# Graph attention, linear attention and mixture-of-experts layer over 6250 nodes

A Trainium2 kernel in raw Bass, and a series of changes to it. Each change is traced through the code, then its result is given.

The kernel gives each engine one instruction block and orders the blocks by semaphores alone. The vector engine computes norms, sorts the edge keys and adds up edge messages; the scalar engine evaluates the table functions and copies PSUM; the tensor engine transposes and multiplies; Pool adds, gathers and seeds residuals; the sync engine issues most plain loads and the stores. Most long loops go through `run`, which peels a head, repeats an unrolled body and finishes the rest, with buffers chosen by `i % unroll`. One-off scalar results are counted on `s_aonce`, one-off tensor results on `s_once`, vector steps on `s_step`, and the expert phase on `s_pd`, `s_pa` and `s_pp`. With N = 6250 there are T = 49 row tiles of 128, taken as NS = 7 supertiles of TS = 7.

## The inputs

The reference program's inputs, by name, type and shape:

~~~text
x: float32 [6250, 256]
src: int32 [206250]
dst: int32 [206250]
L0_gnn_W: float32 [256, 64]
L0_gnn_Wl: float32 [4, 64]
L0_gnn_Wr: float32 [4, 64]
L0_gnn_b: float32 [64]
L0_mix_t: float32 [4]
L0_mix_w_qkv: float32 [256, 384]
L0_mix_mem_kv: float32 [2, 4, 32, 4]
L0_mix_w_out: float32 [128, 256]
L0_mix_b_out: float32 [256]
L0_mix_g_out: float32 [256]
L0_mix_g_pre: float32 [256]
L0_ffn_router_w: float32 [8, 256]
L0_ffn_w1: float32 [8, 256, 256]
L0_ffn_b1: float32 [8, 256]
L0_ffn_w2: float32 [8, 256, 256]
L0_ffn_b2: float32 [8, 256]
~~~

## The kernel

This version passes the check below. Parts that the changes do not touch are left out, as marked.

~~~python
import concourse.bass as bass
from concourse import mybir
from contextlib import ExitStack
ALU = mybir.AluOpType
ACT = mybir.ActivationFunctionType
AX = mybir.AxisListType
F32 = mybir.dt.float32
I32 = mybir.dt.int32
U32 = mybir.dt.uint32
P = 128
LN_EPS = 1e-5
TINY = 1e-12
ROW_BITS = 7
NODE_BITS = 13
PAD_NODE = (1 << NODE_BITS) - 1
KEY_BASE = 0x20000000
def make_plan(levels):
    plan = []
    for k in range(1, ROW_BITS + 1):
        plan += [("plain", "A", k, j) for j in range(k - 1, -1, -1)]
    for k in range(ROW_BITS + 1, levels + 1):
        plan.append(("enter", "B", k, k - 1))
# ... lines 23 to 68 left out
def run(eng, n, unroll, head, body):
    end = head + (n - head) // unroll * unroll
    for i in range(head):
        body(i, i % unroll)
    if end > head:
        with eng.Fori(0, (end - head) // unroll) as turn:
            for u in range(unroll):
                body(turn * unroll + (head + u), (head + u) % unroll)
    for i in range(end, n):
        body(i, i % unroll)
def after(eng, sem, i, lag, per=1):
    if isinstance(i, int) and i < lag:
        return
    eng.wait_ge(sem, (i - lag + 1) * per)
def bcast(ap, axis, n):
    v = ap.unsqueeze(axis)
    shape = list(v.shape)
    shape[axis] = n
    return v.broadcast_to(shape)
def gps_layer(nc, x, src, dst, W, Wl, Wr, gnn_b, w_qkv, mem_kv, w_out, b_out, g_out, g_pre,
              router_w, w1, b1, w2, b2, out):
    N, D = x.shape
    E = src.shape[0]
    HD, C = Wl.shape
    _, MH, MD, MEM = mem_kv.shape
    HID = MH * MD
    NE, _, F = w1.shape
    T = -(-N // P)
    TAIL = N - (T - 1) * P
    SCALE = float(MD) ** -0.5
    KC = D // P
    TS = 7
    NS = T // TS
    HALFT = TS * P // 2
    assert T == TS * NS and HID == P and D == HD * C and F == D
    BLK = P * P
    NB = -(-E // BLK)
    LEVELS = (NB * BLK - 1).bit_length()
    assert NB == 13 and LEVELS == 18 and N <= PAD_NODE
    FULL = (NB - 1) * BLK
    ROWS = (E - FULL) // P
    REST = E - FULL - ROWS * P
    HALVES = ((0, 8), (8, NB))
    GT = 4
    GE = GT * P
    RING = 4
    NG = -(-((E + T * (GE - 1)) // GE) // RING) * RING
    GW = C + HD
    RW = D + HD
# ... lines 118 to 120 left out
    table_d = nc.dram_tensor("gather_table", (T * P, GW), F32).ap()
    sorted_d = nc.dram_tensor("sorted_edges", (NB * BLK * 2,), F32).ap()
    groups_d = nc.dram_tensor("group_table", (P * GT, 2), I32).ap()
    bases_d = nc.dram_tensor("group_bases", (P * GT,), F32).ap()
    with ExitStack() as ctx:
        def sb(name, shape, dt=F32):
            return ctx.enter_context(nc.sbuf_tensor(name, shape, dt))
        def sem(name):
            return ctx.enter_context(nc.semaphore(name))
        ps = ctx.enter_context(nc.psum_tensor("ps", [P, 8, 512], F32))
# ... lines 131 to 150 left out
        A_Q, A_TB = 0, T * HID
        A_E = A_TB + T * GW
        A_K = A_E + 2 * n_sort
        A_END1 = A_K + 3 * n_sort
        A_W1, A_W2 = 0, NE * KC * F
        A_Y = A_W2 + NE * KC * D
        A_H = A_Y + 2 * KC * TS * P
        A_X = A_H + 2 * KC * TS * P
        A_END2 = A_X + 2 * TS * D
        A_G = A_Y
# ... lines 161 to 181 left out
        CQ = GW + HD
# ... lines 183 to 236 left out
        turned = ps[:, 0:4, :].rearrange("p a (b m) -> p (a b) m", m=P)[:, 0:NB, :]
        s_const = sem("s_const")
        s_pad = sem("s_pad")
        s_w = sem("s_w")
        s_xl = sem("s_xl")
        s_edges = sem("s_edges")
        s_step = sem("s_step")
        s_once = sem("s_once")
        s_aonce = sem("s_aonce")
        s_xn = sem("s_xn")
        s_xTp = sem("s_xTp")
# ... lines 248 to 250 left out
        s_kv = sem("s_kv")
        s_base = sem("s_base")
        s_tab = sem("s_tab")
        s_ksub = sem("s_ksub")
        s_kexp = sem("s_kexp")
        s_qTp = sem("s_qTp")
        s_qT = sem("s_qT")
        s_mixp = sem("s_mixp")
        s_arow = sem("s_arow")
        s_afin = sem("s_afin")
        s_key = sem("s_key")
        s_cnt = sem("s_cnt")
        s_turned = sem("s_turned")
        s_right = sem("s_right")
        s_gtd = sem("s_gtd")
        s_row = sem("s_row")
        s_srt = sem("s_srt")
        s_zero = sem("s_zero")
        s_kd = [sem(f"s_kd{i}") for i in range(RING)]
        s_gat = [sem(f"s_gat{i}") for i in range(RING)]
        s_loc = sem("s_loc")
# ... lines 272 to 294 left out
        def sl(i, n=1):
            return slice(i, i + n) if isinstance(i, int) else bass.ds(i, n)
        NW = 16
        PD = ["den", "rden", "avg", "bias", "neg", "elu", "x2", "stats", "mv", "rstd", "nmr", "lmax", "lsub", "lsum",
              "lrec", "prob", "top", "topi", "topf", "psum", "pmax", "prec", "w", "eq1", "c1", "eq2", "c2", "comb"] + [f"b2{u}" for u in range(4)]
        PA = ["eexp", "sd", "y"] + [f"yT{t}" for t in range(TS)] + ["lexp", "cTa", "cTb"]
        PP = [f"yTp{t}" for t in range(TS)] + ["logits", "cTpa", "cTpb"] + [f"b2p{u}" for u in range(4)]
        def count(names, st, name):
            return st * len(names) + names.index(name) + 1
        UNITS = [(0, 2), (2, 4), (4, 6), (6, 7)]
        NU = len(UNITS)
# ... lines 306 to 310 left out
        def _(dve):
            n = [0]
            def step(ins, name=None):
                ins.then_inc(s_step, 1)
                n[0] += 1
                if name:
                    at[name] = n[0]
                dve.wait_ge(s_step, n[0])
            dve.wait_ge(s_const, 4)
            step(dve.memset(eps_t[:, :], LN_EPS))
            step(dve.memset(ctxm[:, :], 0.0))
# ... lines 322 to 338 left out
            dve.wait_ge(s_once, 2)
            step(dve.tensor_copy(wcat[:, :, C:CQ], ps[:, 5, 0:KC * 2 * HD].rearrange("p (k h) -> p k h", k=KC)), "wcat")
            dve.wait_ge(s_xl, 16 * 5)
            for t in range(T):
                ins = dve.bn_stats(stats[:, t, :], base[:, t, :])
            step(ins)
            for t in range(T):
                ins = dve.bn_aggr(mv[:, t, :], stats[:, t, :])
            step(ins, "mv")
            dve.wait_ge(s_aonce, 1)
            step(dve.reciprocal(rstd[:, :], tmpT[:, :]))
            step(dve.scalar_tensor_tensor(out=nmr[:, :], in0=mv[:, :, 0], scalar=-1.0, in1=rstd[:, :], op0=ALU.mult, op1=ALU.mult), "nmr")
            step(dve.tensor_tensor(tmpT[:, :], mv[:, :, 1], rstd[:, :], ALU.mult))
            step(dve.tensor_tensor(tmpT[:, :], tmpT[:, :], rstd[:, :], ALU.mult), "norm2")
            dve.wait_ge(s_aonce, 2)
            step(dve.tensor_scalar(tmpT[:, :], tmpT[:, :], TINY, None, ALU.max))
            step(dve.reciprocal(rsc[:, :], tmpT[:, :]))
            step(dve.tensor_scalar(rsc[:, :], rsc[:, :], float(D) ** 0.5, None, ALU.mult), "rsc")
            def copy_xT(i, u):
                dve.wait_ge(s_xTp, i + 1)
                after(dve, s_proj, i, 2)
                dve.tensor_copy(xnT[u][:, :, :], ps[:, 4 + u, 0:D].rearrange("p (k n) -> p k n", k=KC)).then_inc(s_xT, 1)
            def store_q(i, u):
                dve.wait_ge(s_proj, i + 1)
# ... lines 363 to 371 left out
            dve.wait_ge(s_kv, T)
            dve.wait_ge(s_q, T)
            step(dve.tensor_reduce(kmaxp[:, :], kv[:, 0:T - 1, 0:HID].rearrange("p t c -> p c t"), AX.X, ALU.max))
            step(dve.tensor_tensor(kmaxp[0:TAIL, :], kmaxp[0:TAIL, :], kv[0:TAIL, T - 1, 0:HID], ALU.max), "kmaxp")
            dve.wait_ge(s_once, 3)
            step(dve.tensor_reduce(kmx[:, 0:1], ps[:, 0, 0:P], AX.X, ALU.max))
            step(dve.tensor_reduce(kmx[:, 1:2], mk_t[:, 0, :], AX.X, ALU.max))
            step(dve.tensor_tensor(kmx[:, 0:1], kmx[:, 0:1], kmx[:, 1:2], ALU.max))
            step(dve.tensor_scalar(kmx[:, 2:3], kmx[:, 0:1], -1.0, None, ALU.mult), "nkmx")
            dve.wait_ge(s_base, T)
            step(dve.tensor_scalar(kdiag[:, :], ident[:, :], kmx[:, 0:1], None, ALU.mult), "kdiag")
            dve.wait_ge(s_once, 4)
            step(dve.tensor_copy(kmaxb[:, :], ps[:, 1, 0:P]))
            for c in range(NS):
                kc = kv[:, TS * c:TS * c + TS, 0:HID]
                dve.tensor_tensor(kc, kc, bcast(kmaxb[:, :], 1, TS), ALU.subtract).then_inc(s_ksub, 1)
            q4 = q_all[:, :, :].rearrange("p t (h d) -> p (t h) d", h=MH)
            step(dve.tensor_reduce(qst[:, 0, :], q4, AX.X, ALU.max))
            step(dve.tensor_tensor(q4, q4, bcast(qst[:, 0, :], 2, MD), ALU.subtract), "qsub")
            dve.wait_ge(s_aonce, 4)
            step(dve.tensor_reduce(qst[:, 0, :], q4, AX.X, ALU.add))
            step(dve.reciprocal(qst[:, 1, :], qst[:, 0, :]))
            step(dve.tensor_tensor(q4, q4, bcast(qst[:, 1, :], 2, MD), ALU.mult), "q")
            dve.wait_ge(s_once, 5)
            step(dve.tensor_copy(memT[:, :, :], ps[0:MEM, 2, 0:2 * P].rearrange("p (a n) -> p a n", a=2)), "memT")
            dve.wait_ge(s_once, 6)
            for h in range(MH):
                r = slice(h * MD, h * MD + MD)
                ins = dve.tensor_scalar(ctxm[r, r], ps[r, 3, r], SCALE, None, ALU.mult)
# ... lines 401 to 407 left out
            run(dve, T, 2, 2, att_row)
            dve.wait_ge(s_arow, T)
            for t in range(T):
                if t:
                    dve.wait_ge(s_step, n[0])
                ins = dve.tensor_tensor_reduce(sq[:, :], att[:, t, :], att[:, t, :], 1.0, 0.0, ALU.mult, ALU.add, ss[:, t:t + 1])
                ins.then_inc(s_step, 1)
                n[0] += 1
            at["ss"] = n[0]
            dve.wait_ge(s_aonce, 5)
            step(dve.tensor_scalar(ss[:, :], ss[:, :], TINY, None, ALU.max))
            step(dve.reciprocal(tmpT[:, :], ss[:, :]))
            step(dve.tensor_scalar(tmpT[:, :], tmpT[:, :], float(D) ** 0.5, None, ALU.mult))
            def scale_row(i, u):
                dve.scalar_tensor_tensor(out=att[:, sl(i), :], in0=att[:, sl(i), :], scalar=tmpT[:, sl(i)],
                                         in1=rows_b[:, 1:2, :], op0=ALU.mult, op1=ALU.mult).then_inc(s_afin, 1)
            run(dve, T, 7, 0, scale_row)
            dve.wait_ge(s_afin, T)
            dve.wait_ge(s_base, T)
            step(dve.tensor_tensor(base[:, :, :], base[:, :, :], att, ALU.add), "att")
            dve.wait_ge(s_edges, 96)
            step(dve.tensor_scalar(right.bitcast(I32), src_i, NODE_BITS, KEY_BASE, ALU.logical_shift_left, ALU.bitwise_or))
            dve.tensor_tensor(keys[0].bitcast(I32), right.bitcast(I32), dst_i, ALU.bitwise_or).then_inc(s_key, 1)
            m, cur, done, entries = 1, 0, [1, 1], 0
            for kind, side, k, j in plan:
                a, b = keys[cur], keys[1 - cur]
                if (k, j) == (ROW_BITS, ROW_BITS - 1):
# ... lines 435 to 438 left out
                    a, b = b, a
                if kind == "plain" and j >= 2 * ROW_BITS:
                    dve.wait_ge(s_key, m)
                    reads, lone = outer(a, 1 << (j - 2 * ROW_BITS), NB)
# ... lines 443 to 496 left out
            before = gsel[:, :, :]
            step(dve.tensor_tensor(before, bcast(gtab[:, 2, :], 1, GT), bcast(gidx[:, :], 2, T), ALU.is_le))
            step(dve.tensor_reduce(gsum[:, 0, :], before, AX.X, ALU.add))
            step(dve.tensor_tensor(before, before, bcast(gtab[:, 1, :], 1, GT), ALU.mult))
            step(dve.tensor_reduce(gsum[:, 1, :], before, AX.X, ALU.add))
            step(dve.tensor_tensor(before, bcast(gtab[:, 2, :], 1, GT), bcast(gidx[:, :], 2, T), ALU.is_le))
            step(dve.tensor_tensor(before, before, bcast(gtab[:, 0, :], 1, GT), ALU.mult))
            step(dve.tensor_reduce(gsum[:, 2, :], before, AX.X, ALU.add))
            step(dve.tensor_tensor(gidx[:, :], gidx[:, :], gsum[:, 1, :], ALU.subtract))
            step(dve.scalar_tensor_tensor(out=gsum[:, 2, :], in0=gidx[:, :], scalar=float(GE), in1=gsum[:, 2, :], op0=ALU.mult, op1=ALU.add))
            step(dve.tensor_scalar(gsum[:, 2, :], gsum[:, 2, :], float(E), 2.0, ALU.min, ALU.mult))
            step(dve.tensor_scalar(gsum[:, 0, :], gsum[:, 0, :], float(T - 1), None, ALU.min))
            step(dve.tensor_copy(gout[:, :, 0], gsum[:, 2, :]))
            step(dve.tensor_copy(gout[:, :, 1], gsum[:, 0, :]))
            step(dve.tensor_scalar(gsum[:, 3, :], gsum[:, 0, :], float(P), None, ALU.mult), "groups")
            dve.wait_ge(s_key, m)
            dve.wait_ge(s_cnt, T)
            res, tmp = keys[cur], keys[1 - cur]
            step(dve.tensor_scalar(tmp.bitcast(I32), res.bitcast(I32), NODE_BITS, PAD_NODE, ALU.logical_shift_right, ALU.bitwise_and))
            step(dve.tensor_scalar(pair[:, :, :, 1].bitcast(I32), res.bitcast(I32), PAD_NODE, None, ALU.bitwise_and))
            step(dve.tensor_copy(pair[:, :, :, 0], tmp.bitcast(I32)), "pair")
            dve.wait_ge(s_zero, 1)
            dve.wait_ge(s_row, 32)
            def logits(g, u):
                par = u % 2
                dve.wait_ge(s_el, g + 1)
# ... lines 523 to 530 left out
            def one_hot(g, u):
# ... lines 532 to 535 left out
                dve.wait_ge(s_loc, g + 1)
                dve.tensor_tensor(hot[par][:, :, :], bcast(lane[:, :], 1, GT), bcast(loc[par][:, :], 2, P), ALU.is_equal).then_inc(s_hot, 1)
            def weigh(g, u):
                par = u % 2
                dve.wait_ge(s_e, g + 1)
                e4 = bcast(wx[par][:, :, D:RW], 3, C)
                x4 = bcast(gat[u][:, :, 0:C], 2, HD)
                dve.tensor_tensor(wx[par][:, :, 0:D].rearrange("p c (h d) -> p c h d", h=HD), x4, e4, ALU.mult).then_inc(s_wx, 1)
            def add_up(g, par):
                dve.wait_ge(s_agg, g + 1)
                after(dve, s_acc, g, 1)
                b = dve.value_load(trow[0:1, sl(g * 2 + 1)], min_val=0, max_val=T - 1)
                dve.tensor_tensor(acc[:, bass.ds(b, 1), :], ps[:, 4 + par:5 + par, 0:RW], acc[:, bass.ds(b, 1), :], ALU.add).then_inc(s_acc, 1)
# ... lines 549 to 554 left out
                    weigh(g - 1, (u - 1) % RING)
                if not (first and g < 2):
                    add_up(g - 2, u % 2)
            run(dve, NG, RING, RING, group)
            logits(NG - 1, RING - 1)
            weigh(NG - 1, RING - 1)
            add_up(NG - 2, 0)
            add_up(NG - 1, 1)
            dve.wait_ge(s_acc, NG)
            def did(ins, st, name, plain=False):
                ins.then_inc(s_pd, 1)
                dve.wait_ge(s_pd, count(PD, st, name))
                if plain:
                    dve.sem_inc(s_carry, 1)
            def prepare(st, par, e):
                accs = acc[:, sl(st * TS, TS), :]
                rows = base[:, sl(st * TS, TS), :]
                m4 = mid.rearrange("p t (h d) -> p t h d", h=HD)
                dn = [den[:, k_, :].rearrange("p (t h) -> p t h", t=TS) for k_ in range(2)]
                r = [rt[:, k_, :].rearrange("p (t e) -> p t e", t=TS) for k_ in range(6)]
                lg = ps[:, 6, 0:TS * NE].rearrange("p (t e) -> p t e", t=TS)
                if e == 0:
                    did(dve.tensor_scalar(dn[0], accs[:, :, D:RW], TINY, None, ALU.max), st, "den")
                    did(dve.reciprocal(dn[1], dn[0]), st, "rden")
                    after(dve, s_yin, st, 1)
                    did(dve.tensor_tensor(m4, accs[:, :, 0:D].rearrange("p t (h d) -> p t h d", h=HD), bcast(dn[1], 3, C), ALU.mult), st, "avg")
                if e == 1:
                    m3 = mid.rearrange("p t (h d) -> p (t h) d", h=HD)
                    did(dve.tensor_tensor(m3, m3, bcast(gnnb_t[:, :], 1, TS * HD), ALU.add), st, "bias")
                    did(dve.tensor_scalar(low, mid, 0.0, None, ALU.min), st, "neg")
                    dve.wait_ge(s_pa, count(PA, st, "eexp"))
                    did(dve.scalar_tensor_tensor(out=mid, in0=mid, scalar=0.0, in1=low, op0=ALU.max, op1=ALU.add), st, "elu")
                    did(dve.scalar_tensor_tensor(out=rows, in0=mid, scalar=-1.0, in1=rows, op0=ALU.add, op1=ALU.add), st, "x2")
                if e == 2:
                    for t in range(TS):
                        ins = dve.bn_stats(st2[:, t, :], base[:, sl(st * TS + t), :])
                    did(ins, st, "stats", True)
                    for t in range(TS):
                        ins = dve.bn_aggr(mv2[:, t, :], st2[:, t, :])
                    did(ins, st, "mv")
                    dve.wait_ge(s_pa, count(PA, st, "sd"))
                    did(dve.reciprocal(ln2[:, 1, :], ln2[:, 0, :]), st, "rstd")
                    did(dve.scalar_tensor_tensor(out=ln2[:, 2, :], in0=mv2[:, :, 0], scalar=-1.0, in1=ln2[:, 1, :], op0=ALU.mult, op1=ALU.mult), st, "nmr")
                if e == 5:
                    dve.wait_ge(s_pp, count(PP, st, "logits"))
                    did(dve.tensor_reduce(rs[:, 0, :], lg, AX.X, ALU.max), st, "lmax")
                    did(dve.tensor_tensor(r[0], lg, bcast(rs[:, 0, :], 2, NE), ALU.subtract), st, "lsub")
                if e == 6:
                    dve.wait_ge(s_pa, count(PA, st, "lexp"))
                    did(dve.tensor_reduce(rs[:, 1, :], r[1], AX.X, ALU.add), st, "lsum")
                    did(dve.reciprocal(rs[:, 2, :], rs[:, 1, :]), st, "lrec")
                    did(dve.tensor_tensor(r[2], r[1], bcast(rs[:, 2, :], 2, NE), ALU.mult), st, "prob", True)
                    for t in range(TS):
                        ins = dve.max(top[:, t, :], r[2][:, t, :])
                    did(ins, st, "top", True)
                    for t in range(TS):
                        ins = dve.max_index(topi[:, t, :], top[:, t, :], r[2][:, t, :])
                    did(ins, st, "topi")
                    did(dve.tensor_copy(topf[:, :, 0:2], topi[:, :, 0:2]), st, "topf")
                    did(dve.tensor_tensor(rs[:, 3, :], top[:, :, 0], top[:, :, 1], ALU.add), st, "psum")
                    did(dve.tensor_scalar(rs[:, 3, :], rs[:, 3, :], TINY, None, ALU.max), st, "pmax")
                    did(dve.reciprocal(rs[:, 0, :], rs[:, 3, :]), st, "prec")
                    did(dve.tensor_tensor(top[:, :, 2:4], top[:, :, 0:2], bcast(rs[:, 0, :], 2, 2), ALU.mult), st, "w")
                    for c, (q0, q1) in enumerate((("eq1", "c1"), ("eq2", "c2"))):
                        did(dve.tensor_tensor(r[3 + c], bcast(lane[:, 0:NE], 1, TS), topf[:, :, c:c + 1].broadcast_to([P, TS, NE]), ALU.is_equal), st, q0)
                        did(dve.tensor_tensor(r[3 + c], r[3 + c], top[:, :, 2 + c:3 + c].broadcast_to([P, TS, NE]), ALU.mult), st, q1)
                    did(dve.tensor_tensor(comb[par][:, :, :], r[3], r[4], ALU.add), st, "comb")
                if e == 7:
                    dve.wait_ge(s_yin, st + 1)
                    for u, (t0, t1) in enumerate(UNITS):
                        dve.wait_ge(s_pp, count(PP, st, f"b2p{u}"))
                        tok = base[:, sl(st * TS + t0, t1 - t0), :]
                        did(dve.tensor_tensor(tok, ps[:, 6 + u % 2, 0:(t1 - t0) * D].rearrange("p (t c) -> p t c", c=D),
                                              tok, ALU.add), st, f"b2{u}")
            def gather_in(st, par, e, u):
# ... lines 630 to 638 left out
                ins.then_inc(s_moe, 1)
            def supertile(st, par, last=False):
                for e in range(NE):
                    if not last:
                        prepare(st + 1, 1 - par, e)
                    for u in range(NU):
                        gather_in(st, par, e, u)
# ... lines 646 to 650 left out
        def _(pe):
            pe.wait_ge(s_const, 4)
            pe.wait_ge(s_w, 16 * NW)
            small = ps[:, 4, :]
# ... lines 655 to 664 left out
            pe.transpose(small[:, o:o + KC], gpre_r[:, :], ident[0:KC, 0:KC]).then_inc(s_once, 1)
            pe.wait_ge(s_step, at["small"])
            for k in range(KC):
                ins = pe.matmul(ps[:, 5, k * 2 * HD:(k + 1) * 2 * HD], wT[:, k, :], wlrT[:, :], start=True, stop=True)
            ins.then_inc(s_once, 1)
            pe.wait_ge(s_step, at["wcat"])
            def turn_x(i, u):
                pe.wait_ge(s_xn, i + 1)
# ... lines 673 to 683 left out
                turn_x(i, u)
                if not (isinstance(i, int) and i == 0):
                    project(i - 1, 1 - u)
            run(pe, T, 2, 4, tile)
            project(T - 1, (T - 1) % 2)
            pe.wait_ge(s_step, at["kmaxp"])
            pe.transpose(ps[:, 0, 0:P], kmaxp[:, :], ident[:, :]).then_inc(s_once, 1)
            pe.wait_ge(s_step, at["kdiag"])
            pe.matmul(ps[:, 1, 0:P], ones[:, :], kdiag[:, :], start=True, stop=True).then_inc(s_once, 1)
            pe.wait_ge(s_aonce, 3)
            pe.transpose(ps[0:MEM, 2, 0:P], mexp[:, :], ident[:, :])
            pe.transpose(ps[0:MEM, 2, P:2 * P], mk_t[:, 1, :], ident[:, :]).then_inc(s_once, 1)
            for t in range(T):
                if t % TS == 0:
                    pe.wait_ge(s_kexp, t // TS + 1)
                r = slice(0, P if t < T - 1 else TAIL)
                pe.matmul(ps[:, 3, 0:HID], kv[r, t, HID:2 * HID], kv[r, t, 0:HID], start=(t == 0), stop=False)
                pe.matmul(ps[:, 4, 0:1], kv[r, t, 0:HID], ones[r, 0:1], start=(t == 0), stop=False)
            pe.wait_ge(s_step, at["memT"])
            pe.matmul(ps[:, 3, 0:HID], memT[:, 1, :], memT[:, 0, :], start=False, stop=True)
            pe.matmul(ps[:, 4, 0:1], memT[:, 0, :], ones[0:MEM, 0:1], start=False, stop=True).then_inc(s_once, 1)
            pe.wait_ge(s_step, at["ctxm"])
            pe.matmul(ps[:, 5, 0:D], ctxm[:, :], wout_s[:, :], start=True, stop=True).then_inc(s_once, 1)
            pe.wait_ge(s_step, at["mixw"])
            pe.wait_ge(s_step, at["q"])
            def turn_q(i, u):
                after(pe, s_qT, i, 2)
                pe.transpose(ps[:, 6 + u:7 + u, 0:P], q_all[:, i, :] if isinstance(i, int) else q_all[:, sl(i), :], ident[:, :]).then_inc(s_qTp, 1)
            def mix(i, u):
                pe.wait_ge(s_qT, i + 1)
                after(pe, s_arow, i, 2)
                pe.matmul(ps[:, u, 0:D], qT[u], mixw[:, :], start=True, stop=True).then_inc(s_mixp, 1)
            for t in range(T):
                turn_q(t, t % 2)
                if t:
                    mix(t - 1, (t - 1) % 2)
            mix(T - 1, (T - 1) % 2)
            for i, (_, side, k, j) in enters:
                done, cur = at[plan[i - 1]]
                for h, part in enumerate(HALVES):
                    pe.wait_ge(s_key, done[h])
                    for t in range(*part):
                        ins = pe.transpose(turned[:, t, :], keys[cur][:, t, :], ident[:, :])
                    ins.then_inc(s_turned, 1)
            pe.wait_ge(s_cnt, T)
            pe.matmul(ps[:, 5, 0:T], ones[:, :], cnt[:, :], start=True, stop=True).then_inc(s_once, 1)
            pe.wait_ge(s_row, 32)
            def turn_hot(g, u):
                par = u % 2
                pe.wait_ge(s_hot, g + 1)
                after(pe, s_hT, g, 2)
                for c in range(GT):
                    ins = pe.transpose(ps[:, par, c * P:c * P + P], hot[par][:, c, :], ident[:, :])
                ins.then_inc(s_hTp, 1)
# ... lines 738 to 760 left out
            def prepare(st, par, e):
                if e == 4:
                    pe.wait_ge(s_pa, count(PA, st, "y"))
                    after(pe, s_pd, st, 1, len(PD))
                    for t in range(TS):
                        if t >= 2:
                            pe.wait_ge(s_pa, count(PA, st, f"yT{t - 2}"))
                        for k in range(KC):
                            ins = pe.transpose(ps[:, 6 + t % 2, k * P:k * P + P], mid[:, t, k * P:k * P + P], ident[:, :])
                        ins.then_inc(s_pp, 1)
                if e == 5:
                    pe.wait_ge(s_pa, count(PA, st, f"yT{TS - 1}"))
                    for t in range(TS):
                        for k in range(KC):
                            ins = pe.matmul(ps[:, 6, t * NE:(t + 1) * NE], yT[par][:, k, t * P:t * P + P], rwT[:, k, :], start=(k == 0), stop=(k == KC - 1))
                    ins.then_inc(s_pp, 1)
                if e == 7:
                    pe.wait_ge(s_pd, count(PD, st, "comb"))
                    for t in range(4):
                        ins = pe.transpose(ps[0:NE, 7, t * P:t * P + P], comb[par][:, t, :], ident[:, :])
                    ins.then_inc(s_pp, 1)
                    for t in range(4, TS):
                        ins = pe.transpose(ps[0:NE, 6, (t - 4) * P:(t - 3) * P], comb[par][:, t, :], ident[:, :])
                    ins.then_inc(s_pp, 1)
                    for u, (t0, t1) in enumerate(UNITS):
                        if u == 0:
                            pe.wait_ge(s_pa, count(PA, st, "cTb"))
                        if u >= 2:
                            pe.wait_ge(s_pd, count(PD, st, f"b2{u - 2}"))
                        for t in range(t0, t1):
                            ins = pe.matmul(ps[:, 6 + u % 2, (t - t0) * D:(t - t0 + 1) * D], combT[:, t, :], b2_s[:, :], start=True, stop=True)
                        ins.then_inc(s_pp, 1)
# ... lines 793 to 801 left out
            def outward(st, par, e):
                pe.wait_ge(s_g, (st * NE + e) * 4 + 4)
                for u, (t0, t1) in enumerate(UNITS):
# ... lines 805 to 810 left out
                    ins.then_inc(s_y, 1)
            def supertile(st, par, last=False):
                for e in range(NE):
                    if not last:
                        prepare(st + 1, 1 - par, e)
                    if e < NE - 1:
                        hidden(st, par, e + 1)
                    elif not last:
                        hidden(st + 1, 1 - par, 0)
                    outward(st, par, e)
            for e in range(NE):
                prepare(0, 0, e)
            pe.wait_ge(s_ew, 32 * NE)
            hidden(0, 0, 0)
            run(pe, NS - 1, 2, 2, lambda st, par: supertile(st, par))
            supertile(NS - 1, (NS - 1) % 2, True)
        @block.scalar
        def _(act):
            act.wait_ge(s_step, at["mv"])
            act.activation(tmpT[:, :], mv[:, :, 1], ACT.Sqrt, bias=eps_t[:, 0:1]).then_inc(s_aonce, 1)
            act.wait_ge(s_step, at["norm2"])
            act.activation(tmpT[:, :], tmpT[:, :], ACT.Sqrt, scale=float(D)).then_inc(s_aonce, 1)
            act.wait_ge(s_step, at["rsc"])
            def normalise(i, u):
                after(act, s_xTp, i, 2)
                after(act, s_base, i, 2)
                act.activation(xn[u][:, :], base[:, i, :] if isinstance(i, int) else base[:, sl(i), :].rearrange("p a c -> p (a c)"),
                               ACT.Identity, bias=nmr[:, sl(i)], scale=rstd[:, sl(i)]).then_inc(s_xn, 1)
            def store_kv(i, u):
                act.wait_ge(s_q, i + 1)
# ... lines 841 to 847 left out
            store_kv(T - 1, (T - 1) % 2)
            act.wait_ge(s_step, at["nkmx"])
            act.activation(mexp[:, :], mk_t[:, 0, :], ACT.Exp, bias=kmx[:, 2:3]).then_inc(s_aonce, 1)
            for c in range(NS):
                act.wait_ge(s_ksub, c + 1)
                kc = kv[:, TS * c:TS * c + TS, 0:HID]
                act.activation(kc, kc, ACT.Exp).then_inc(s_kexp, 1)
            act.wait_ge(s_step, at["qsub"])
            act.activation(q_all[:, :, :], q_all[:, :, :], ACT.Exp).then_inc(s_aonce, 1)
            def copy_qT(i, u):
                act.wait_ge(s_qTp, i + 1)
                after(act, s_mixp, i, 2)
                act.activation(qT[u], ps[:, 6 + u, 0:P], ACT.Copy).then_inc(s_qT, 1)
            run(act, T, 2, 2, copy_qT)
            act.wait_ge(s_step, at["ss"])
            act.activation(ss[:, :], ss[:, :], ACT.Sqrt).then_inc(s_aonce, 1)
            act.wait_ge(s_edges, 96)
            act.wait_ge(s_qTp, T)
            for b in range(T):
                if b >= 2:
                    act.wait_ge(s_cnt, b - 1)
                junk = arena[:, (b % 2) * n_sort:(b % 2 + 1) * n_sort].rearrange("p (t l) -> p t l", t=NB)
                act.activation(junk, src_i, ACT.Sign, bias=nthr[:, b:b + 1], accum_out=cnt[:, b:b + 1]).then_inc(s_cnt, 1)
            turns = 0
            for i, (_, side, k, j) in enters:
                parts = ((0, NB),) if side == "B" and k > 2 * ROW_BITS else HALVES
                for part in parts:
                    turns += 2 // len(parts)
                    act.wait_ge(s_turned, turns)
                    pairs = enter_pairs(k, part, NB)[0] if side == "B" else [(lambda v: inner(v, P // 2, part), 0)]
                    for pick, _ in pairs:
                        ins = act.activation(pick(right)[1], pick(turned)[1], ACT.Copy)
                    ins.then_inc(s_right, 1)
            act.wait_ge(s_srt, 16)
            act.wait_ge(s_tab, 16)
            act.wait_ge(s_step, at["pair"])
            for e in range(NE):
                act.dma_start(w1_s[:, e, :, :], w1[e].rearrange("(k p) f -> p k f", p=P)).then_inc(s_ew, 16)
# ... lines 886 to 902 left out
            def did(ins):
                ins.then_inc(s_pa, 1)
            def prepare(st, par, e):
                if e == 1:
                    act.wait_ge(s_pd, count(PD, st, "neg"))
                    did(act.activation(low, low, ACT.Exp))
                if e == 2:
                    act.wait_ge(s_pd, count(PD, st, "mv"))
                    did(act.activation(ln2[:, 0, :], mv2[:, :, 1], ACT.Sqrt, bias=eps_t[:, 0:1]))
                if e == 3:
                    act.wait_ge(s_pd, count(PD, st, "nmr"))
                    for t in range(TS):
                        ins = act.activation(mid[:, t:t + 1, :], base[:, sl(st * TS + t), :], ACT.Identity, bias=ln2[:, 2, t:t + 1], scale=ln2[:, 1, t:t + 1])
                    did(ins)
                if e == 4:
                    for t in range(TS):
                        act.wait_ge(s_pp, count(PP, st, f"yTp{t}"))
                        did(act.activation(yT[par][:, :, t * P:t * P + P], ps[:, 6 + t % 2, 0:D].rearrange("p (k n) -> p k n", k=KC), ACT.Copy))
                if e == 5:
                    act.wait_ge(s_pd, count(PD, st, "lsub"))
                    did(act.activation(rt[:, 1, :], rt[:, 0, :], ACT.Exp))
                if e == 7:
                    act.wait_ge(s_pp, count(PP, st, "cTpa"))
                    did(act.activation(combT[:, 0:4, :], ps[0:NE, 7, :].rearrange("p (t n) -> p t n", t=4), ACT.Copy))
                    act.wait_ge(s_pp, count(PP, st, "cTpb"))
                    did(act.activation(combT[:, 4:TS, :], ps[0:NE, 6, 0:(TS - 4) * P].rearrange("p (t n) -> p t n", t=TS - 4), ACT.Copy))
            def gelus(st, par, e):
# ... lines 930 to 932 left out
                for f in range(KC):
                    for c in range(2):
                        act.wait_ge(s_h, (st * NE + e) * 4 + f * 2 + c + 1)
                        act.activation(hT[e % 2][:, f, c * HALFT:(c + 1) * HALFT], ps[:, f * 2 + c, 0:HALFT], ACT.Gelu,
                                       bias=b1_t[:, e, f:f + 1]).then_inc(s_g, 1)
            def supertile(st, par, last=False):
                for e in range(NE):
                    if not last:
                        prepare(st + 1, 1 - par, e)
                    if e < NE - 1:
                        gelus(st, par, e + 1)
                    elif not last:
                        gelus(st + 1, 1 - par, 0)
# ... lines 946 to 951 left out
        def _(pool):
            pool.memset(src_i[:, NB - 1, :], PAD_NODE).then_inc(s_pad, 1)
            pool.memset(dst_i[:, NB - 1, :], 0).then_inc(s_pad, 1)
            pool.memset(base[:, T - 1, :], 0.0).then_inc(s_pad, 1)
            pool.memset(ident[:, :], 0.0).then_inc(s_pad, 1)
            pool.memset(ones[:, :], 1.0).then_inc(s_const, 1)
            pool.iota(lane_i[:, :], [[1, P]], base=0, channel_multiplier=0).then_inc(s_const, 1)
            pool.iota(row_i[:, :], [[1, 1]], base=0, channel_multiplier=GT).then_inc(s_const, 1)
            pool.wait_ge(s_pad, 4)
            pool.affine_select(out=ident[:, :], in_=ident[:, :], compare_op=ALU.not_equal, fill=1.0, base=0,
                               pattern=[[-1, P]], channel_multiplier=1).then_inc(s_const, 1)
            def add_x(i, u):
                pool.wait_ge(s_xn, i + 1)
                b = base[:, sl(i), :]
                pool.tensor_tensor(b, b, xn[u][:, :].unsqueeze(1), ALU.add).then_inc(s_base, 1)
            run(pool, T, 2, 2, add_x)
            pool.wait_ge(s_step, at["att"])
            pool.memset(big[:, :], 0.0).then_inc(s_zero, 1)
            pool.wait_ge(s_tab, 16)
            def gather(g, u):
                pool.wait_ge(s_kd[u], loaded(g, u))
                after(pool, s_wx, g, RING)
                pool.sem_inc(s_carry_pool, 1)
                for c in range(GT):
                    pool.indirect_dma_start(gat[u][:, c, :], None, table_d,
                                            bass.IndirectOffsetOnAxis(ap=kd[u][:, c, 1:2].bitcast(I32), axis=0)).then_inc(s_gat[u], 16)
            run(pool, NG, RING, RING, gather)
            def seed(st, par):
                pool.wait_ge(s_pa, count(PA, st, "y"))
                tok = base[:, sl(st * TS, TS), :]
                pool.tensor_tensor(tok, tok, mid, ALU.add).then_inc(s_yin, 1)
            run(pool, NS, 2, 2, seed)
        @block.sync
        def _(sp):
            loads = [(wcat[:, k, 0:C], W[k * P:k * P + P, :]) for k in range(KC)]
            loads += [(wcat[:, k, CQ:], w_qkv[k * P:k * P + P, :]) for k in range(KC)]
            loads += [(wlr[0:HD, :], Wr), (wlr[HD:2 * HD, :], Wl), (rw_s[:, :], router_w), (wout_s[:, :], w_out), (b2_s[:, :], b2)]
            loads += [(b1_r[:, :], b1.rearrange("e (k p) -> (e k) p", p=P)), (gpre_r[:, :], g_pre.rearrange("(k p) -> k p", p=P))]
            loads += [(mk_t[:, a, :], mem_kv[a].rearrange("h d m -> (h d) m")) for a in range(2)]
            for dst_, src_ in loads:
                sp.dma_start(dst_, src_).then_inc(s_w, 16)
            sp.dma_start(rows_b[:, 0, :], b_out.partition_broadcast(P)).then_inc(s_w, 16)
            sp.dma_start(rows_b[:, 1, :], g_out.partition_broadcast(P)).then_inc(s_w, 16)
            sp.dma_start(gnnb_t[:, :], gnn_b.partition_broadcast(P)).then_inc(s_w, 16)
            sp.wait_ge(s_pad, 4)
            xm = x[0:(T - 1) * P, :].rearrange("(t p) c -> p t c", p=P)
            for c in range(4):
                sp.dma_start(base[:, 12 * c:12 * c + 12, :], xm[:, 12 * c:12 * c + 12, :]).then_inc(s_xl, 16)
            sp.dma_start(base[0:TAIL, T - 1, :], x[(T - 1) * P:N, :]).then_inc(s_xl, 16)
            for buf, d in ((src_i, src), (dst_i, dst)):
                sp.dma_start(buf[:, 0:NB - 1, :], d[0:FULL].rearrange("(t m l) -> m t l", m=P, l=P)).then_inc(s_edges, 16)
                sp.dma_start(buf[0:ROWS, NB - 1, :], d[FULL:FULL + ROWS * P].rearrange("(m l) -> m l", l=P)).then_inc(s_edges, 16)
                sp.dma_start(buf[ROWS:ROWS + 1, NB - 1, 0:REST], d[FULL + ROWS * P:E].rearrange("(m l) -> m l", m=1)).then_inc(s_edges, 16)
            sp.wait_ge(s_q, T)
            sp.dma_start(table_d.rearrange("(t p) c -> p t c", p=P), tb).then_inc(s_tab, 16)
            sp.wait_ge(s_step, at["groups"])
            sp.dma_start(groups_d.rearrange("(p c) a -> p (c a)", c=GT), gout[:, :, :].rearrange("p c a -> p (c a)")).then_inc(s_gtd, 16)
            sp.dma_start(bases_d.rearrange("(p c) -> p c", c=GT), gsum[:, 3, :]).then_inc(s_gtd, 16)
            sp.wait_ge(s_gtd, 32)
            sp.dma_start(trow[:, :], groups_d.rearrange("(a p) c -> a (p c)", a=1)).then_inc(s_row, 16)
            sp.dma_start(bases[:, :], bases_d.partition_broadcast(P)).then_inc(s_row, 16)
            sp.wait_ge(s_step, at["pair"])
            sp.dma_start(sorted_d.rearrange("(t m c) -> m t c", m=P, c=2 * P), pair.rearrange("p t l c -> p t (l c)")).then_inc(s_srt, 16)
            sp.wait_ge(s_srt, 16)
            sp.wait_ge(s_row, 32)
            def load_group(g, u):
                if not (isinstance(g, int) and g < RING):
                    sp.wait_ge(s_loc, g - RING + 1)
                    sp.wait_ge(s_gat[u], gathered(g, u) - 16 * GT)
                first = sp.value_load(trow[0:1, sl(g * 2)], min_val=0, max_val=E * 2)
                sp.dma_start(kd[u][:, :, :].rearrange("p c a -> p (c a)"),
                             sorted_d[bass.ds(first, GE * 2)].rearrange("(p c) -> p c", p=P)).then_inc(s_kd[u], 16)
            run(sp, NG, RING, RING, load_group)
            def store(st, par):
                sp.wait_ge(s_moe, (st + 1) * (NE * NU))
                rows = out[0:(T - 1) * P, :].rearrange("(t p) c -> p t c", p=P)
                if isinstance(st, int) and st == NS - 1:
                    sp.dma_start(rows[:, TS * st:T - 1, :], base[:, TS * st:T - 1, :]).then_inc(s_out[par], 16)
                    sp.dma_start(out[(T - 1) * P:N, :], base[0:TAIL, T - 1, :]).then_inc(s_out[par], 16)
                else:
                    sp.dma_start(rows[:, sl(st * TS, TS), :], base[:, sl(st * TS, TS), :]).then_inc(s_out[par], 16)
            run(sp, NS - 1, 2, 2, store)
            store(NS - 1, (NS - 1) % 2)
            sp.wait_ge(s_out[0], 16 * ((NS + 1) // 2 + 1))
            sp.wait_ge(s_out[1], 16 * (NS // 2))
_INS = ["x", "src", "dst", "L0_gnn_W", "L0_gnn_Wl", "L0_gnn_Wr", "L0_gnn_b", "L0_mix_w_qkv", "L0_mix_mem_kv", "L0_mix_w_out",
        "L0_mix_b_out", "L0_mix_g_out", "L0_mix_g_pre", "L0_ffn_router_w", "L0_ffn_w1", "L0_ffn_b1", "L0_ffn_w2", "L0_ffn_b2"]
_OUTS = [((6250, 256), "float32")]
def kernel(**inputs):
# ... lines 1041 to 1046 left out
    for name in _INS:
        a = _np.ascontiguousarray(inputs[name])
        arrays[f"in_{name}_dram"] = a
        args.append(nc.dram_tensor(f"in_{name}_dram", a.shape, _mybir.dt.from_np(a.dtype), kind="ExternalInput").ap())
    for i, (shape, dtype) in enumerate(_OUTS):
        dt = _mybir.dt.from_np(_np.dtype(dtype))
        args.append(nc.dram_tensor(f"out_{i}_dram", shape, dt, kind="ExternalOutput").ap())
# ... lines 1054 to 1057 left out
~~~

## The check

Each version is built for the chip and then run in the instruction-level simulator with its race detector on. The run must end, and the outputs must be finite and agree with the reference within bounds. A version can fail by a data race (a PSUM bank conflict among them), a semaphore race, a deadlock, NaN or inf, wrong values, a read of memory that it has not written, or a refusal by the build. The simulator fills memory that was never written with NaN and refuses most reads of bytes that still belong to an earlier tile.

## Change 1, to the kernel above

~~~diff
--- before.py
+++ after.py
@@ -690,7 +690,7 @@
             pe.transpose(ps[:, 0, 0:P], kmaxp[:, :], ident[:, :]).then_inc(s_once, 1)
             pe.wait_ge(s_step, at["kdiag"])
             pe.matmul(ps[:, 1, 0:P], ones[:, :], kdiag[:, :], start=True, stop=True).then_inc(s_once, 1)
-            pe.wait_ge(s_aonce, 3)
+            pe.wait_ge(s_aonce, 4)
             pe.transpose(ps[0:MEM, 2, 0:P], mexp[:, :], ident[:, :])
             pe.transpose(ps[0:MEM, 2, P:2 * P], mk_t[:, 1, :], ident[:, :]).then_inc(s_once, 1)
             for t in range(T):
@@ -725,7 +725,7 @@
                     for t in range(*part):
                         ins = pe.transpose(turned[:, t, :], keys[cur][:, t, :], ident[:, :])
                     ins.then_inc(s_turned, 1)
-            pe.wait_ge(s_cnt, T)
+            pe.wait_ge(s_aonce, 1)
             pe.matmul(ps[:, 5, 0:T], ones[:, :], cnt[:, :], start=True, stop=True).then_inc(s_once, 1)
             pe.wait_ge(s_row, 32)
             def turn_hot(g, u):
@@ -826,6 +826,11 @@
             supertile(NS - 1, (NS - 1) % 2, True)
         @block.scalar
         def _(act):
+            act.wait_ge(s_edges, 96)
+            act.wait_ge(s_step, at["const"])
+            for b in range(T):
+                ins = act.activation(right, src_i, ACT.Sign, bias=nthr[:, b:b + 1], accum_out=cnt[:, b:b + 1])
+            ins.then_inc(s_aonce, 1)
             act.wait_ge(s_step, at["mv"])
             act.activation(tmpT[:, :], mv[:, :, 1], ACT.Sqrt, bias=eps_t[:, 0:1]).then_inc(s_aonce, 1)
             act.wait_ge(s_step, at["norm2"])
~~~

The change puts T Sign activations, writing `right` and `cnt`, and one `s_aonce` increment at the head of the scalar block, keeps the later Sign loop, and edits two tensor-engine waits. Two things are to be checked: whether each vector-engine wait on `s_aonce` is met only after the activation whose result it reads, and whether the matmul on `cnt` is ordered against every write of `cnt`.

The scalar block now raises `s_aonce` in the order last Sign, "mv" Sqrt, "norm2" Sqrt, `mexp`, "qsub" Exp, `ss` Sqrt, while the vector engine still asks for 1, 2, 4 and 5. `dve.wait_ge(s_aonce, 1)` is met by a Sign, so `dve.reciprocal(rstd[:, :], tmpT[:, :])` can precede the Sqrt of `tmpT`: a fault. The head's writes of `cnt` lie behind the tensor engine's wait at 4. The kept loop's lie ahead of the scalar Copies from `turned`, which the `enters` transposes overwrite under `s_key` alone, so that place holds.

What decides comes earlier. All 49 head activations write `right`, and only the last carries an increment. The second rewrites the first one's bytes with no wait. The Trainium skill's page "ScalarE: Activation LUTs" has back-to-back ACTIVATEs overlapping, so queue position does not end the first write. This data race stands at the second Sign, ahead of the 49th that gives the early increment. On a chip this pair alone does no harm: the vector engine rewrites `right` before reading it.

Verdict: it fails with a data race.

Result: the version failed with a data race.

~~~text
RaceCondition: Single-core race (core 0)
WRITE(arena) without proper synchronization with prior op WRITE(arena) which is Activation instruction #1, but this WRITE is only synchronized with Activation instructions through #0.
Prior Instruction I-6853 : ACT Activation wait:S[s_step]>=7 out=[dt.float32@arena_set+16260:[[18944, 128], [1, 1664]], dt.float32@cnt_set:[[49, 128], [1, 1]]] in=[dt.int32@arena_set+9604:[[18944, 128], [1, 1664]], dt.float32@nthr_set:[[49, 128], [1, 1]], 1, 0] func=ActivationFunctionType.Sign 
Current Instruction I-6854 : ACT Activation out=[dt.float32@arena_set+16260:[[18944, 128], [1, 1664]], dt.float32@cnt_set+1:[[49, 128], [1, 1]]] in=[dt.int32@arena_set+9604:[[18944, 128], [1, 1664]], dt.float32@nthr_set+1:[[49, 128], [1, 1]], 1, 0] func=ActivationFunctionType.Sign 
~~~

## Change 2, to the kernel above

~~~diff
--- before.py
+++ after.py
@@ -345,12 +345,12 @@
             for t in range(T):
                 ins = dve.bn_aggr(mv[:, t, :], stats[:, t, :])
             step(ins, "mv")
-            dve.wait_ge(s_aonce, 1)
+            dve.wait_ge(s_aonce, 2)
             step(dve.reciprocal(rstd[:, :], tmpT[:, :]))
             step(dve.scalar_tensor_tensor(out=nmr[:, :], in0=mv[:, :, 0], scalar=-1.0, in1=rstd[:, :], op0=ALU.mult, op1=ALU.mult), "nmr")
             step(dve.tensor_tensor(tmpT[:, :], mv[:, :, 1], rstd[:, :], ALU.mult))
             step(dve.tensor_tensor(tmpT[:, :], tmpT[:, :], rstd[:, :], ALU.mult), "norm2")
-            dve.wait_ge(s_aonce, 2)
+            dve.wait_ge(s_aonce, 3)
             step(dve.tensor_scalar(tmpT[:, :], tmpT[:, :], TINY, None, ALU.max))
             step(dve.reciprocal(rsc[:, :], tmpT[:, :]))
             step(dve.tensor_scalar(rsc[:, :], rsc[:, :], float(D) ** 0.5, None, ALU.mult), "rsc")
~~~

The change raises the vector engine's first two thresholds on `s_aonce` from 1 and 2 to 2 and 3, and leaves the increments of that semaphore as they were. Two things are to be checked: whether `s_aonce` can reach 2 before the vector engine reaches the step "norm2", and whether it can reach 3 before the vector engine reaches the step "rsc".

The scalar block opens with `act.wait_ge(s_step, at["mv"])` and a Sqrt of `tmpT`, which raises `s_aonce` to 1. Its next line is `act.wait_ge(s_step, at["norm2"])`, and only the Sqrt behind that raises `s_aonce` to 2. On the vector engine "norm2" is the fourth step after "mv": the reciprocal, "nmr", a product into `tmpT`, then "norm2". All four stand behind `dve.wait_ge(s_aonce, 2)`.

So the circle closes there. The vector engine has finished "mv" and holds at `s_aonce` = 1, wanting 2. The scalar engine has given its one increment and holds for an `s_step` count four above "mv". Neither queue can move.

The threshold of 3 is a second circle of the same kind. The third increment rides on the `mexp` activation, behind `act.wait_ge(s_step, at["rsc"])` and `act.wait_ge(s_step, at["nkmx"])`, and "rsc" stands behind the wait for 3. It is never reached, because the vector engine is already held. `normalise` never starts, so the tensor engine and Pool wait on `s_xn` as well: a deadlock.

Verdict: it deadlocks.

Result: the version deadlocked.

~~~text
DeadlockException: Deadlock detected!
simulate(): machine quiescent with 30 timeline(s) still parked — deadlock:
  core 0 I-183: parked on SemWait { wait: SyncWait { sync_type: semaphore, id: 107, ant_name: Some("s_aonce"), wait_mode: sem_ge_imm, wait_value: Some(2), wait_reg: None }, receive_overhead_ns: 7 }
  core 0 I-185: parked on DeviceAcquire { device: Engine { engine: DVE, component: WAIT_STAGE }, role: OTHER, parts: DeviceParts { mask: 65535, mode: 0 } }
  core 0 I-187: parked on DeviceAcquire { device: Engine { engine: DVE, component: WAIT_STAGE }, role: OTHER, parts: DeviceParts { mask: 65535, mode: 0 } }
  core 0 I-189: parked on DeviceAcquire { device: Engine { engine: DVE, component: WAIT_STAGE }, role: OTHER, parts: DeviceParts { mask: 65535, mode: 0 } }
[cut]
~~~

## Change 3, to the kernel above

~~~diff
--- before.py
+++ after.py
@@ -259,7 +259,6 @@
         s_arow = sem("s_arow")
         s_afin = sem("s_afin")
         s_key = sem("s_key")
-        s_cnt = sem("s_cnt")
         s_turned = sem("s_turned")
         s_right = sem("s_right")
         s_gtd = sem("s_gtd")
@@ -345,12 +344,12 @@
             for t in range(T):
                 ins = dve.bn_aggr(mv[:, t, :], stats[:, t, :])
             step(ins, "mv")
-            dve.wait_ge(s_aonce, 1)
+            dve.wait_ge(s_aonce, 2)
             step(dve.reciprocal(rstd[:, :], tmpT[:, :]))
             step(dve.scalar_tensor_tensor(out=nmr[:, :], in0=mv[:, :, 0], scalar=-1.0, in1=rstd[:, :], op0=ALU.mult, op1=ALU.mult), "nmr")
             step(dve.tensor_tensor(tmpT[:, :], mv[:, :, 1], rstd[:, :], ALU.mult))
             step(dve.tensor_tensor(tmpT[:, :], tmpT[:, :], rstd[:, :], ALU.mult), "norm2")
-            dve.wait_ge(s_aonce, 2)
+            dve.wait_ge(s_aonce, 3)
             step(dve.tensor_scalar(tmpT[:, :], tmpT[:, :], TINY, None, ALU.max))
             step(dve.reciprocal(rsc[:, :], tmpT[:, :]))
             step(dve.tensor_scalar(rsc[:, :], rsc[:, :], float(D) ** 0.5, None, ALU.mult), "rsc")
@@ -378,7 +377,6 @@
             step(dve.tensor_reduce(kmx[:, 1:2], mk_t[:, 0, :], AX.X, ALU.max))
             step(dve.tensor_tensor(kmx[:, 0:1], kmx[:, 0:1], kmx[:, 1:2], ALU.max))
             step(dve.tensor_scalar(kmx[:, 2:3], kmx[:, 0:1], -1.0, None, ALU.mult), "nkmx")
-            dve.wait_ge(s_base, T)
             step(dve.tensor_scalar(kdiag[:, :], ident[:, :], kmx[:, 0:1], None, ALU.mult), "kdiag")
             dve.wait_ge(s_once, 4)
             step(dve.tensor_copy(kmaxb[:, :], ps[:, 1, 0:P]))
@@ -388,7 +386,7 @@
             q4 = q_all[:, :, :].rearrange("p t (h d) -> p (t h) d", h=MH)
             step(dve.tensor_reduce(qst[:, 0, :], q4, AX.X, ALU.max))
             step(dve.tensor_tensor(q4, q4, bcast(qst[:, 0, :], 2, MD), ALU.subtract), "qsub")
-            dve.wait_ge(s_aonce, 4)
+            dve.wait_ge(s_aonce, 5)
             step(dve.tensor_reduce(qst[:, 0, :], q4, AX.X, ALU.add))
             step(dve.reciprocal(qst[:, 1, :], qst[:, 0, :]))
             step(dve.tensor_tensor(q4, q4, bcast(qst[:, 1, :], 2, MD), ALU.mult), "q")
@@ -414,7 +412,7 @@
                 ins.then_inc(s_step, 1)
                 n[0] += 1
             at["ss"] = n[0]
-            dve.wait_ge(s_aonce, 5)
+            dve.wait_ge(s_aonce, 6)
             step(dve.tensor_scalar(ss[:, :], ss[:, :], TINY, None, ALU.max))
             step(dve.reciprocal(tmpT[:, :], ss[:, :]))
             step(dve.tensor_scalar(tmpT[:, :], tmpT[:, :], float(D) ** 0.5, None, ALU.mult))
@@ -510,7 +508,7 @@
             step(dve.tensor_copy(gout[:, :, 1], gsum[:, 0, :]))
             step(dve.tensor_scalar(gsum[:, 3, :], gsum[:, 0, :], float(P), None, ALU.mult), "groups")
             dve.wait_ge(s_key, m)
-            dve.wait_ge(s_cnt, T)
+            dve.wait_ge(s_aonce, 1)
             res, tmp = keys[cur], keys[1 - cur]
             step(dve.tensor_scalar(tmp.bitcast(I32), res.bitcast(I32), NODE_BITS, PAD_NODE, ALU.logical_shift_right, ALU.bitwise_and))
             step(dve.tensor_scalar(pair[:, :, :, 1].bitcast(I32), res.bitcast(I32), PAD_NODE, None, ALU.bitwise_and))
@@ -690,7 +688,7 @@
             pe.transpose(ps[:, 0, 0:P], kmaxp[:, :], ident[:, :]).then_inc(s_once, 1)
             pe.wait_ge(s_step, at["kdiag"])
             pe.matmul(ps[:, 1, 0:P], ones[:, :], kdiag[:, :], start=True, stop=True).then_inc(s_once, 1)
-            pe.wait_ge(s_aonce, 3)
+            pe.wait_ge(s_aonce, 4)
             pe.transpose(ps[0:MEM, 2, 0:P], mexp[:, :], ident[:, :])
             pe.transpose(ps[0:MEM, 2, P:2 * P], mk_t[:, 1, :], ident[:, :]).then_inc(s_once, 1)
             for t in range(T):
@@ -725,7 +723,7 @@
                     for t in range(*part):
                         ins = pe.transpose(turned[:, t, :], keys[cur][:, t, :], ident[:, :])
                     ins.then_inc(s_turned, 1)
-            pe.wait_ge(s_cnt, T)
+            pe.wait_ge(s_aonce, 1)
             pe.matmul(ps[:, 5, 0:T], ones[:, :], cnt[:, :], start=True, stop=True).then_inc(s_once, 1)
             pe.wait_ge(s_row, 32)
             def turn_hot(g, u):
@@ -826,6 +824,11 @@
             supertile(NS - 1, (NS - 1) % 2, True)
         @block.scalar
         def _(act):
+            act.wait_ge(s_edges, 96)
+            act.wait_ge(s_step, at["const"])
+            for b in range(T):
+                ins = act.activation(right, src_i, ACT.Sign, bias=nthr[:, b:b + 1], accum_out=cnt[:, b:b + 1])
+            ins.then_inc(s_aonce, 1)
             act.wait_ge(s_step, at["mv"])
             act.activation(tmpT[:, :], mv[:, :, 1], ACT.Sqrt, bias=eps_t[:, 0:1]).then_inc(s_aonce, 1)
             act.wait_ge(s_step, at["norm2"])
@@ -861,13 +864,6 @@
             run(act, T, 2, 2, copy_qT)
             act.wait_ge(s_step, at["ss"])
             act.activation(ss[:, :], ss[:, :], ACT.Sqrt).then_inc(s_aonce, 1)
-            act.wait_ge(s_edges, 96)
-            act.wait_ge(s_qTp, T)
-            for b in range(T):
-                if b >= 2:
-                    act.wait_ge(s_cnt, b - 1)
-                junk = arena[:, (b % 2) * n_sort:(b % 2 + 1) * n_sort].rearrange("p (t l) -> p t l", t=NB)
-                act.activation(junk, src_i, ACT.Sign, bias=nthr[:, b:b + 1], accum_out=cnt[:, b:b + 1]).then_inc(s_cnt, 1)
             turns = 0
             for i, (_, side, k, j) in enters:
                 parts = ((0, NB),) if side == "B" and k > 2 * ROW_BITS else HALVES
~~~

The change moves the Sign activations to the head of the scalar block with `right` as their output, replaces `s_cnt` by one `s_aonce` increment, renumbers the waits on `s_aonce`, and drops the `s_base` wait before `kdiag`. Two things are to be checked: whether successive Sign activations may write `right` with no wait between them, and whether `kdiag` may be written while `add_x` is unfinished.

The head loop runs b from 0 to 48, and each turn issues `act.activation(right, src_i, ACT.Sign, bias=nthr[:, b:b + 1], accum_out=cnt[:, b:b + 1])`. The column of `cnt` moves with b; `right` does not. Only the last activation gets `ins.then_inc(s_aonce, 1)`, and no wait stands inside the loop. The removed loop alternated two pieces of `arena` and, from b = 2, held turn b for `act.wait_ge(s_cnt, b - 1)`. Here turn 1 writes all the bytes of turn 0 while back-to-back activations overlap, so two writes of `right` are unordered: a data race at the second Sign. The values are scratch, rewritten by the vector engine before any use, so the chip's result would not suffer from this pair.

`normalise(48)` asks `s_base` for 47 of its 49 counts. The dropped line made the vector engine wait for the other two, so `kdiag` may be written with `add_x` unfinished on tiles 47 and 48. That order is lost too, but it comes later: the vector engine must first see `s_aonce` at 2, which the scalar queue gives only behind all 49 Signs.

Verdict: it fails with a data race.

Result: the version failed with a data race.

~~~text
RaceCondition: Single-core race (core 0)
WRITE(arena) without proper synchronization with prior op WRITE(arena) which is Activation instruction #1, but this WRITE is only synchronized with Activation instructions through #0.
Prior Instruction I-6852 : ACT Activation wait:S[s_step]>=7 out=[dt.float32@arena_set+16260:[[18944, 128], [1, 1664]], dt.float32@cnt_set:[[49, 128], [1, 1]]] in=[dt.int32@arena_set+9604:[[18944, 128], [1, 1664]], dt.float32@nthr_set:[[49, 128], [1, 1]], 1, 0] func=ActivationFunctionType.Sign 
Current Instruction I-6853 : ACT Activation out=[dt.float32@arena_set+16260:[[18944, 128], [1, 1664]], dt.float32@cnt_set+1:[[49, 128], [1, 1]]] in=[dt.int32@arena_set+9604:[[18944, 128], [1, 1664]], dt.float32@nthr_set+1:[[49, 128], [1, 1]], 1, 0] func=ActivationFunctionType.Sign 
~~~

## Change 4, to the kernel above

~~~diff
--- before.py
+++ after.py
@@ -690,7 +690,7 @@
             pe.transpose(ps[:, 0, 0:P], kmaxp[:, :], ident[:, :]).then_inc(s_once, 1)
             pe.wait_ge(s_step, at["kdiag"])
             pe.matmul(ps[:, 1, 0:P], ones[:, :], kdiag[:, :], start=True, stop=True).then_inc(s_once, 1)
-            pe.wait_ge(s_aonce, 3)
+            pe.wait_ge(s_aonce, 4)
             pe.transpose(ps[0:MEM, 2, 0:P], mexp[:, :], ident[:, :])
             pe.transpose(ps[0:MEM, 2, P:2 * P], mk_t[:, 1, :], ident[:, :]).then_inc(s_once, 1)
             for t in range(T):
@@ -725,7 +725,7 @@
                     for t in range(*part):
                         ins = pe.transpose(turned[:, t, :], keys[cur][:, t, :], ident[:, :])
                     ins.then_inc(s_turned, 1)
-            pe.wait_ge(s_cnt, T)
+            pe.wait_ge(s_aonce, 1)
             pe.matmul(ps[:, 5, 0:T], ones[:, :], cnt[:, :], start=True, stop=True).then_inc(s_once, 1)
             pe.wait_ge(s_row, 32)
             def turn_hot(g, u):
~~~

The change raises the tensor engine's wait before the `mexp` transpose from 3 to 4 on `s_aonce`, and replaces its wait on `s_cnt` before the `cnt` matmul by `s_aonce` at 1. Two things are to be checked: whether `s_aonce` reaches 4 without work the tensor engine has yet to issue, and whether the remaining waits order the matmul after the last Sign activation's write of `cnt`.

The fourth `s_aonce` increment rides on the Exp of `q_all`, behind `s_ksub` counts and the step "qsub". Those follow the copy of `kmaxb`, which the vector engine makes once `s_once` is 4. That count comes from the `kdiag` matmul, issued just above the raised wait. From there to the Exp the chain runs on the vector and scalar engines only, so 4 arrives, and `mexp`, the third increment, is done.

All 49 Signs write `cnt` in the scalar block ahead of the Copies that read `turned`. The tensor engine rewrites `turned` at each entry, and `make_plan` appends two "enter" steps for every k from 8 to 18. In front of those transposes stands `pe.wait_ge(s_key, done[h])`, the line that keeps them off until the previous entry's Copies have read. The Trainium skill's PSUM page calls ScalarE's queue strict FIFO, and this block signals seven `mid` writes by one increment on the last. Finished Copies therefore mean finished Signs. The `cnt` matmul follows the last of these waits, so `s_aonce` at 1 need not hold it.

Verdict: it passes the check.

Result: the version passed the check.

## Change 5, to the kernel above

~~~diff
--- before.py
+++ after.py
@@ -510,7 +510,7 @@
             step(dve.tensor_copy(gout[:, :, 1], gsum[:, 0, :]))
             step(dve.tensor_scalar(gsum[:, 3, :], gsum[:, 0, :], float(P), None, ALU.mult), "groups")
             dve.wait_ge(s_key, m)
-            dve.wait_ge(s_cnt, T)
+            dve.wait_ge(s_aonce, 1)
             res, tmp = keys[cur], keys[1 - cur]
             step(dve.tensor_scalar(tmp.bitcast(I32), res.bitcast(I32), NODE_BITS, PAD_NODE, ALU.logical_shift_right, ALU.bitwise_and))
             step(dve.tensor_scalar(pair[:, :, :, 1].bitcast(I32), res.bitcast(I32), PAD_NODE, None, ALU.bitwise_and))
@@ -563,9 +563,9 @@
             dve.wait_ge(s_acc, NG)
             def did(ins, st, name, plain=False):
                 ins.then_inc(s_pd, 1)
+                if plain:
+                    dve.wait_ge(s_const, 4)
                 dve.wait_ge(s_pd, count(PD, st, name))
-                if plain:
-                    dve.sem_inc(s_carry, 1)
             def prepare(st, par, e):
                 accs = acc[:, sl(st * TS, TS), :]
                 rows = base[:, sl(st * TS, TS), :]
~~~

The change replaces the vector engine's `s_cnt` wait before `pair` by `s_aonce` at 1, and in `did` replaces the `s_carry` increment by a wait on `s_const` placed before the `s_pd` wait. Two things are to be checked: whether the Sign activations have finished with any bytes that `tmp` and `pair` overwrite, and whether `bn_aggr`, `max` and `max_index` are held until `s_pd` reaches its count.

The vector engine has already waited for `s_aonce` at 5, so the new wait at 1 passes at once. Directly above it stands `dve.wait_ge(s_key, m)`, with m the count of the finished sort whose result `res` reads. The tensor engine's `enters` loop rewrites `turned` behind `pe.wait_ge(s_key, done[h])`, and that count is what tells it the scalar Copies of the previous entry have read `turned`. The Copies stand behind all 49 Signs in ScalarE's strict FIFO queue. A count that covers Copies covers Signs, and m is no smaller than the `done` of any entry. Whatever bytes `tmp` and `pair` take, the Signs have left them.

In `did`, `s_const` gets its four increments from Pool, and the vector block opened by waiting for them, so the inner wait passes. `dve.wait_ge(s_pd, count(PD, st, name))` is now the last line. PD has 32 names, so it asks for 32·st plus 8, 16 and 17 after "stats", "prob" and "top". `bn_aggr`, `max` and `max_index` follow it in program order and are held. No printed line waits on `s_carry`.

Verdict: it passes the check.

Result: the version passed the check.
